# Rescheduling of the first-pair start-up, early layer norms, softmax scaling and end-of-attention PE work in a raw-Bass transformer block

A Trainium2 kernel in raw Bass, reviewed for correctness before it was run.

## The reference

~~~python
import numpy as np
import jax
import jax.numpy as jnp
def _softmax(x, axis=-1):
    return jax.nn.softmax(x, axis=axis)
def _gelu(x):
    return jax.nn.gelu(x, approximate=True)
def _silu(x):
    return jax.nn.silu(x)
def _sigmoid(x):
    return jax.nn.sigmoid(x)
def _layernorm(x, axis=-1, eps=1e-05):
    m = jnp.mean(x, axis=axis, keepdims=True)
    v = jnp.var(x, axis=axis, keepdims=True)
    return (x - m) / jnp.sqrt(v + eps)
def _scatter_add(tgt, idx, src, axis=0):
    return tgt.at[idx].add(src)
def _segment_sum(src, seg, n):
    return jax.ops.segment_sum(src, seg, n)
kernel_name = 'mk_seq_preln_d1_jaxref_r8_a2981b'
def setup_inputs(seed: int=0):
    np.random.seed(seed)
    _w = jnp.asarray
    def _L0_attn_setup():
        import jax, jax.numpy as jnp
        import numpy as np
        D_K, D_MODEL, NUM_HEADS = (64, 128, 16)
        def _xavier(key, shape):
            fan_in, fan_out = (shape[-2], shape[-1])
            limit = float(np.sqrt(6.0 / (fan_in + fan_out)))
            return jax.random.uniform(key, shape, jnp.float32, -limit, limit)
        key = jax.random.key(seed)
        kx, kq, kk, kv, ko = jax.random.split(key, 5)
        x = jax.random.normal(kx, (2, 256, D_MODEL), dtype=jnp.float32)
        w_q = _xavier(kq, (NUM_HEADS, D_MODEL, D_K))
        w_k = _xavier(kk, (NUM_HEADS, D_MODEL, D_K))
        w_v = _xavier(kv, (NUM_HEADS, D_MODEL, D_K))
        w_o = _xavier(ko, (NUM_HEADS * D_K, D_MODEL))
        return {'x': x, 'w_q': w_q, 'w_k': w_k, 'w_v': w_v, 'w_o': w_o}
    _L0_attn_in = _L0_attn_setup()
    def _L0_ffn_setup():
        import math
        import jax, jax.numpy as jnp
        import numpy as np
        B, S, D, F, E = (8, 256, 128, 512, 8)
        CAPACITY_FACTOR = 1.0
        key = jax.random.key(seed)
        k1, k2, k3, k4 = jax.random.split(key, 4)
        x = jax.random.normal(k1, (B, S, D), dtype=jnp.float32)
        Wr = jax.random.normal(k2, (D, E), dtype=jnp.float32) * (1.0 / math.sqrt(D))
        W1 = jax.random.normal(k3, (E, D, F), dtype=jnp.float32) * (1.0 / math.sqrt(D))
        W2 = jax.random.normal(k4, (E, F, D), dtype=jnp.float32) * (1.0 / math.sqrt(F))
        return {'x': x, 'Wr': Wr, 'W1': W1, 'W2': W2}
    _L0_ffn_in = _L0_ffn_setup()
    _d = {'L0_attn_x': _L0_attn_in['x'], 'L0_attn_w_q': _L0_attn_in['w_q'], 'L0_attn_w_k': _L0_attn_in['w_k'], 'L0_attn_w_v': _L0_attn_in['w_v'], 'L0_attn_w_o': _L0_attn_in['w_o'], 'L0_ffn_Wr': _L0_ffn_in['Wr'], 'L0_ffn_W1': _L0_ffn_in['W1'], 'L0_ffn_W2': _L0_ffn_in['W2']}
    _x0 = _d['L0_attn_x']
    _d['L0_attn_x'] = jax.random.normal(jax.random.fold_in(jax.random.key(seed), 1), (4, 1024, 128), dtype=_x0.dtype)
    del _x0
    return _d
def reference(L0_attn_x, L0_attn_w_q, L0_attn_w_k, L0_attn_w_v, L0_attn_w_o, L0_ffn_Wr, L0_ffn_W1, L0_ffn_W2):
    def _L0_attn_ref(x, w_q, w_k, w_v, w_o):
        import jax, jax.numpy as jnp
        import numpy as np
        D_K, D_MODEL, NUM_HEADS = (64, 128, 16)
        def _xavier(key, shape):
            fan_in, fan_out = (shape[-2], shape[-1])
            limit = float(np.sqrt(6.0 / (fan_in + fan_out)))
            return jax.random.uniform(key, shape, jnp.float32, -limit, limit)
        scale = 1.0 / jnp.sqrt(jnp.asarray(D_K, dtype=jnp.float32))
        q = jnp.einsum('bsd,hdk->bhsk', x, w_q)
        k = jnp.einsum('bsd,hdk->bhsk', x, w_k)
        v = jnp.einsum('bsd,hdk->bhsk', x, w_v)
        scores = jnp.einsum('bhqk,bhmk->bhqm', q, k) * scale
        weights = jax.nn.softmax(scores, axis=-1)
        z = jnp.einsum('bhqm,bhmk->bhqk', weights, v)
        b, h, s, dk = z.shape
        z = jnp.transpose(z, (0, 2, 1, 3)).reshape(b, s, h * dk)
        z = jnp.einsum('bse,ed->bsd', z, w_o)
        return x + z
    def _L0_ffn_ref(x, Wr, W1, W2):
        import math
        import jax, jax.numpy as jnp
        import numpy as np
        B, S, D, F, E = (8, 256, 128, 512, 8)
        CAPACITY_FACTOR = 1.0
        b, s, d = x.shape
        t = b * s
        cap = max(math.ceil(t * CAPACITY_FACTOR / E), 1)
        xf = x.reshape(t, d)
        probs = jax.nn.softmax(xf.astype(jnp.float32) @ Wr, axis=-1)
        eidx = jnp.argmax(probs, axis=-1)
        p_tok = jnp.take_along_axis(probs, eidx[:, None], axis=1)[:, 0]
        onehot = jax.nn.one_hot(eidx, E, dtype=jnp.int32)
        rank_all = jnp.cumsum(onehot, axis=0) - onehot
        rank = jnp.take_along_axis(rank_all, eidx[:, None], axis=1)[:, 0]
        keep = rank < cap
        slot = jnp.where(keep, rank, cap)
        dispatch = jnp.zeros((E, cap + 1), dtype=jnp.int32).at[eidx, slot].set(jnp.arange(t, dtype=jnp.int32))
        valid = jnp.zeros((E, cap + 1), dtype=bool).at[eidx, slot].set(keep)
        dispatch = dispatch[:, :cap]
        valid = valid[:, :cap]
        xe = xf[dispatch]
        h = jnp.maximum(jnp.einsum('ecd,edf->ecf', xe, W1), 0.0)
        ye = jnp.einsum('ecf,efd->ecd', h, W2)
        pe = p_tok[dispatch]
        ye = ye * (pe * valid.astype(ye.dtype))[:, :, None]
        y = jnp.zeros((t, d), dtype=x.dtype).at[dispatch.reshape(-1)].add(ye.reshape(E * cap, d).astype(x.dtype))
        return y.reshape(b, s, d)
    x = L0_attn_x
    x = x + _L0_attn_ref(_layernorm(x, axis=-1), L0_attn_w_q, L0_attn_w_k, L0_attn_w_v, L0_attn_w_o)
    x = x + _L0_ffn_ref(_layernorm(x, axis=-1), L0_ffn_Wr, L0_ffn_W1, L0_ffn_W2)
    return x
_drawn_inputs = setup_inputs
def setup_inputs(seed=0):
    import zlib
    import numpy as np
    out = dict(_drawn_inputs(seed))
    spreads = {}
    factors = {}
    for name, (base, spread) in spreads.items():
        noise = np.random.default_rng([zlib.crc32(name.encode()), seed]).standard_normal(out[name].shape)
        drawn = base * np.exp(spread * noise) if base else spread * noise
        out[name] = jnp.asarray(drawn.astype(out[name].dtype))
    for name, factor in factors.items():
        out[name] = (out[name] * factor).astype(out[name].dtype)
    return out
~~~

## The kernel before

This version passed the check below.

Parts that the change does not touch are left out, as marked.

~~~python
from contextlib import ExitStack
import concourse.bass as bass
from concourse import mybir
F32 = mybir.dt.float32
F32R = mybir.dt.float32r
I32 = mybir.dt.int32
U32 = mybir.dt.uint32
BF16 = mybir.dt.bfloat16
ALU = mybir.AluOpType
ACT = mybir.ActivationFunctionType
AX_X = mybir.AxisListType.X
P = 128
HALF = 512
EPS = 1e-5
OCTS = 4
def block_kernel(nc, x_in, w_q, w_k, w_v, w_o, w_r, w_1, w_2, out):
    B, S, D = x_in.shape
    H, _, DK = w_q.shape
    E, _, F = w_1.shape
    T = B * S
    TT = T // P
    QT = S // P
    KT = S // P
    HT = HALF // P
    PAIRS = B * H // 2
    HALVES = 2 * PAIRS
    HP = H // 2
    CAP = -(-T // E)
    FC = F // P
    ST = CAP // P
    SCALE = 1.0 / float(DK) ** 0.5
    KC = DK + 1
    UNITS = 2 * KT
# ... lines 34 to 40 left out
    W = 2 * D + 2
    slots_d = nc.dram_tensor("tokens_by_slot", (E * CAP, W), F32, kind="Internal").ap()
    out_rows = out.rearrange("b s d -> (b s) d")
    with ExitStack() as ctx:
        def sb(name, shape, dt=F32):
            return ctx.enter_context(nc.sbuf_tensor(name, shape, dt))
        def sem(name):
            return ctx.enter_context(nc.semaphore(name))
# ... lines 49 to 66 left out
        with ExitStack() as later:
            def sb_later(name, shape, dt=F32):
                return later.enter_context(nc.sbuf_tensor(name, shape, dt))
# ... lines 70 to 87 left out
        V = [sb(f"V{i}", [P, KT * P]) for i in range(2)]
# ... lines 89 to 95 left out
        XE = min(E, KT * S // (ST * W))
# ... lines 97 to 104 left out
        ps_w = ctx.enter_context(nc.psum_tensor("ps_w", [P, 2 * S], F32))
        ps_m = [ctx.enter_context(nc.psum_tensor(f"ps_m{i}", [P, S], F32)) for i in range(2)]
# ... lines 107 to 206 left out
        end_sums = [lent_qk, ps_z]
        end_turns = [lent_qk, lent_max]
        def down_bank(e, st):
            if e == E - 1:
                return [lent_out, lent_max, ps_s[2], lent_turn][st][:, 0:P]
            return [ps_z, lent_out][e % 2][:, st * P:(st + 1) * P]
        def qk_bank(j, use):
            return {(1, 0): ps_s[1], (1, 2): lent_turn}.get((j, use), lent_qk)
        first_k = [ps_m[0][:, g * HALF:(g + 1) * HALF] for g in range(2)]
        first_q = [ps_m[1][:, 0:HALF], ps_s[0]]
        first_keys = ring[:, 0:S]
        first_rest_k, first_rest_q = (a[:, :].bitcast(F32R) for a in acc)
        block = ctx.enter_context(nc.Block())
        LAST_BY_PE = 2
        CLEAR_FROM, CLEARED = 3, 2 * P
        LAST = PAIRS - 1
        def joint(j):
            return j < LAST - 1
        def sums_no(j, h):
# ... lines 226 to 235 left out
        SPLIT_IN = {0: 0}
        SPLIT_IN.update((HP * b - 2, b) for b in range(1, B))
        def early(j, ahead):
            return j + ahead if 1 <= j + ahead < B else None
        ROUTE_FROM = PAIRS - 9
# ... lines 241 to 244 left out
        ROUTED = [(b, 0, QT) for b in range(B - 1)] + [(B - 1, g * HT, HT) for g in range(2)]
# ... lines 246 to 257 left out
        def _(sp):
            for g in range(2):
                sp.dma_start(x2[:, g * HALF:(g + 1) * HALF].rearrange("p (n d) -> p n d", d=D),
                             x_t[0][:, g * HT:(g + 1) * HT, :]).then_inc(x_loaded[0] if g else x_first, 16)
            def load_tokens(b):
                sp.dma_start(x2[:, b * S:(b + 1) * S].rearrange("p (n d) -> p n d", d=D),
# ... lines 264 to 283 left out
            def place_first():
                own = [slice(0, DK), slice(DK, P)]
                sp.wait_ge(first_cast, 4)
                for p in range(2):
                    sp.dma_start(keysB[0][p][0:DK, :].bitcast(F32),
                                 keysA[0][p][own[p], :].bitcast(F32)).then_inc(first_placed[0], 16)
                for g in range(2):
                    c = slice(g * HALF, (g + 1) * HALF)
                    sp.wait_ge(first_cast, 6 + 2 * g)
                    for p in range(2):
                        sp.dma_start(queriesA[0][p][own[1 - p], c].bitcast(F32),
                                     queriesA[0][p][own[p], c].bitcast(F32)).then_inc(first_placed[g], 16)
                    if g == 0:
                        sp.wait_ge(first_low, 2)
                        sp.dma_start(queriesB[0][1][0:DK, c].bitcast(F32),
                                     first_rest_q[own[1], c].bitcast(F32)).then_inc(first_placed[g], 16)
                        sp.wait_ge(first_key_low, 4)
                        for p in range(2):
# ... lines 302 to 304 left out
                    else:
                        sp.wait_ge(first_low, 4)
                        sp.dma_start(queriesB[0][1][0:DK, c].bitcast(F32),
                                     first_rest_q[own[1], c].bitcast(F32)).then_inc(first_placed[g], 16)
            def place(j, par, use):
                half, p = divmod(use, 2)
# ... lines 311 to 316 left out
                if use < 3:
                    sp.dma_start(keysA[par][p][hi, c].bitcast(F32), k).then_inc(high_placed[s], 16)
                sp.dma_start(queriesA[par][p][hi, c].bitcast(F32), q).then_inc(high_placed[s], 16)
                sp.dma_start(queriesA[par][p][lo, c].bitcast(F32), q).then_inc(high_placed[s], 16)
                sp.dma_start(keysB[par][p][0:DK, c].bitcast(F32), k).then_inc(high_placed[s], 16)
                sp.wait_ge(qk_low, 4 * (j - 1) + use + 1)
# ... lines 323 to 363 left out
            def store_residual(b):
                if b < B - 1:
                    sp.wait_ge(wo_added, 2 * HP * (b + 1))
                else:
                    sp.wait_ge(end_added, QT)
                sp.dma_start(out_t[b], x2[:, b * S:(b + 1) * S].rearrange("p (n d) -> p n d", d=D)
                             ).then_inc(residual_stored, 16)
# ... lines 371 to 381 left out
            for b in range(B):
                sp.wait_ge(scattered[b], 16 * QT)
            for e in range(E):
                if e >= XE:
# ... lines 386 to 391 left out
        def _(pool):
# ... lines 393 to 397 left out
            pool.iota(iota_e, pattern=[[0, QT], [1, E]], base=0, channel_multiplier=0,
                      allow_small_or_imprecise_dtypes=True).then_inc(consts, 1)
            pool.wait_ge(consts, 3)
            for n in range(4):
# ... lines 402 to 406 left out
            def then(ins):
                steps[0] += 1
                ins.then_inc(root_chain, 1)
                pool.wait_ge(root_chain, steps[0])
            def inverse_root(n):
                v, y, t = (roots[:, n, k, :] for k in range(3))
                pool.wait_ge(moments_ready, 2 * n + 2)
# ... lines 414 to 423 left out
                pool.tensor_scalar(t, t, -1.0, 0.0, ALU.mult, ALU.add).then_inc(root_ready, 1)
            def residual(b):
                pool.wait_ge(h_ready, 2 * b + 2)
                at = x2[:, b * S:(b + 1) * S].rearrange("p (t d) -> p t d", d=D)
# ... lines 428 to 436 left out
            def number_rows(b):
                if b == 0:
                    pool.wait_ge(slots_cleared, 16 * (E * CAP // CLEARED))
                if b >= 2:
                    pool.wait_ge(scattered[b - 2], 16 * QT)
                pool.iota(rows[b % 2][:, :, W - 1].bitcast(I32), pattern=[[P, QT]], base=b * S,
                          channel_multiplier=1).then_inc(row_numbers, 1)
            def scatter(u, tiles):
                b, t0, nt = ROUTED[u]
                pool.wait_ge(row_numbers, b + 1)
# ... lines 447 to 449 left out
                for t in tiles:
                    i = b * QT + t
                    pool.indirect_dma_start(
                        out=slots_d, in_=rows[b % 2][:, t, :], in_offset=None,
                        out_offset=bass.IndirectOffsetOnAxis(ap=scatter_at[:, i:i + 1].bitcast(U32), axis=0),
                        bounds_check=E * CAP - 1, oob_is_err=False).then_inc(scattered[b], 16)
            def split_low_weights(j, par):
                pool.wait_ge(w_high_split, j - 1)
# ... lines 458 to 472 left out
                    before = acc[h][:, :]
                pool.tensor_tensor(acc[h][:, :], before, P_both(kt), ALU.add).then_inc(summed, 1)
            def pair(j, par, b):
                for h in range(2):
                    for kt in range(1, KT - LAST_BY_PE if known(j, LAST) and h == 1 else KT):
                        if (h, kt) == (0, 4) and not known(j, LAST - 1, LAST):
                            split_low_weights(j + 2, par)
                        if j in SPLIT_IN and kt == (3 if known(j, 0) and h == 1 else 5):
                            split_low_tokens(SPLIT_IN[j], h)
                        if early(j, 1) is not None and (h, kt) == (1, 1):
                            inverse_root(early(j, 1))
                        if early(j, 0) is not None and (h, kt) == (0, 5):
                            residual(early(j, 0))
                        if routed(j, "a") is not None and (h, kt) == (1, 5):
                            inverse_root(B + routed(j, "a"))
                        if routed(j, "b") is not None and (h, kt) == (0, 3):
                            number_rows(routed(j, "b"))
                        if known(j, LAST) and (h, kt) == (0, 3):
                            number_rows(B - 1)
                        if routed(j, "d") is not None and h == 1 and kt % 2 == 1:
                            scatter(routed(j, "d"), [kt // 2])
                        if routed(j, "e") is not None and (h, kt) == (0, 1):
                            scatter(routed(j, "e"), range(4, QT))
                        add_up(j, h, kt)
            in_order(pool, pair)
# ... lines 498 to 500 left out
            for e in range(E):
                for n in range(ST):
                    pool.wait_ge(ye_ready, e * ST + n + 1)
                    pool.indirect_dma_start(
                        out=out_rows, in_=ye[e % 2][:, n * D:(n + 1) * D], in_offset=None,
                        out_offset=bass.IndirectOffsetOnAxis(ap=xe(e)[:, n, W - 1:W].bitcast(U32), axis=0),
                        bounds_check=T - 1, oob_is_err=False).then_inc(stored[e % 2], 16)
        @block.scalar
        def _(act):
            def copy_hT(b, g):
                n = 2 * b + g
                act.wait_ge(h_turned, n + 1)
# ... lines 513 to 533 left out
            def normalise(n, b, g, tile, done):
# ... lines 535 to 539 left out
                ins.then_inc(done, 1)
            def first_norm(b, g):
                if b >= 2:
                    act.wait_ge(residual_ready, b - 1)
# ... lines 544 to 565 left out
            def cast_first(done, bank, to, c):
                act.wait_ge(qk_done, done)
                for p, r in enumerate((slice(0, DK), slice(DK, P))):
                    act.activation(to[0][p][r, c], bank[r, :], ACT.Copy).then_inc(first_cast, 1)
            def cast_qk(j, par, use):
                s = use % 2
                bank = qk_bank(j, use)
                if not (known(j, 1) and use < 2):
                    act.wait_ge(high_placed[s], (112 if s else 128) * (j - 1) + 64 * (use // 2))
                    act.wait_ge(qk_low, 4 * (j - 1) + use - 1)
                act.wait_ge(qk_done, 4 * j + use + 1)
# ... lines 577 to 582 left out
            def split_high_tokens(b, g):
# ... lines 584 to 587 left out
                act.activation(h_high[:, c], hT[:, at:at + HALF], ACT.Copy).then_inc(high_split, 1)
            def copy_v(j, par, half, bank):
                act.wait_ge(v_done, 2 * j + half + 1)
                act.activation(V[par][:, half * HALF:(half + 1) * HALF], bank,
                               ACT.Copy).then_inc(v_copied, 1)
            def copy_max(j, h, bank):
                act.wait_ge(c_turned, 2 * j + h + 1)
                act.activation(mxt[h][:, :], bank[0:2 * HT, 0:P], ACT.Copy).then_inc(c_copied, 1)
            def copy_z(j, h):
                act.wait_ge(pv_done, 2 * (2 * j + h) + 2)
                if j >= 2:
                    act.wait_ge(wo_done, out_no(j - 2, h))
                act.activation(z[j % 2][h][:, :], ps_z[:, :], ACT.Copy).then_inc(z_copied, 1)
            def copy_sums_out(j, h):
                act.wait_ge(sums_done, sums_no(j, h))
# ... lines 603 to 610 left out
            def unit(j, oct, k):
# ... lines 612 to 616 left out
                act.wait_ge(scores_ready, 2 * UNITS * j + 8 * oct + k + 1)
                act.activation(P_tile(kt, p), ps_s[k % 3][:, :], ACT.Exp, scale=SCALE).then_inc(exp_done, 1)
            def pair(j, par, b):
                nxt = 1 - par
                last = known(j, LAST)
                for oct in range(OCTS):
# ... lines 623 to 639 left out
                    unit(j, oct, 4)
                    if oct in (0, 2) and not last:
                        copy_v(j + 1, nxt, oct // 2, lent_out)
                    if known(j, 0) and oct == 0:
                        cast_qk(1, 1, 2)
                    if oct == 1:
                        copy_max(j, 1, lent_max)
                    if oct == 3 and not last:
                        copy_max(j + 1, 0, lent_max)
                    if early(j, 0) is not None and oct in (1, 2):
                        copy_hT(early(j, 0), oct - 1)
                    if routed(j, "c") is not None and oct < 2:
                        copy_h2T(routed(j, "c"), oct)
                    for k in range(5, 8):
                        unit(j, oct, k)
                    if oct == 0 and not known(j, LAST - 1, LAST):
                        split_high_weights(j + 2, par)
                    if j in SPLIT_IN and oct in (0, 2):
                        split_high_tokens(SPLIT_IN[j], oct // 2)
                    if early(j, 1) is not None and oct == 3:
                        first_norm(early(j, 1), 0)
                    if early(j, 0) is not None and oct == 0:
                        first_norm(early(j, 0), 1)
                    if CLEAR_FROM <= j < CLEAR_FROM + E * CAP // CLEARED // OCTS:
                        clear_slots(OCTS * (j - CLEAR_FROM) + oct)
                    if routed(j, "b") is not None and oct >= 2:
                        second_norm(routed(j, "b"), oct - 2)
                    if routed(j, "c") is not None and oct < 2:
                        copy_sums(routed(j, "c"), oct)
                    if routed(j, "c") is not None and oct == 3:
                        shares(routed(j, "c"))
            first_half, second_half = slice(0, HALF), slice(HALF, S)
            cast_first(1, first_k[0], keysA, first_half)
            cast_first(2, first_k[1], keysA, second_half)
            cast_first(3, first_q[0], queriesA, first_half)
            for g in range(2):
                act.activation(first_keys[:, g * HALF:(g + 1) * HALF], first_k[g], ACT.Copy).then_inc(first_copied, 1)
            copy_max(0, 0, lent_max)
            cast_first(4, first_q[1], queriesA, second_half)
            cast_qk(1, 1, 0)
            copy_v(0, 0, 0, ps_s[2])
            copy_v(0, 0, 1, ps_z)
            in_order(act, pair)
            act.wait_ge(logits_done, B - 1)
            end_copy(0, 0)
            end_copy(0, 1)
            copy_z(LAST, 1)
            copy_sums(B - 1, 0)
            end_norm(0)
            shares(B - 1)
            copy_sums_out(LAST, 1)
# ... lines 691 to 719 left out
        def _(dve):
            dve.memset(ident[:, :], 1.0).then_inc(dve_consts, 1)
            dve.memset(upper[:, :], 1.0).then_inc(dve_consts, 1)
            dve.memset(ones[:, :], 1.0).then_inc(dve_consts, 1)
# ... lines 724 to 743 left out
            def first_moments(b, g):
                dve.wait_ge(x_first if (b, g) == (0, 0) else x_loaded[b], 16)
                find_moments(b, b, g)
            def inverse_root(n, c):
                v, y, t = (roots[:, n, k, c] for k in range(3))
                dve.wait_ge(moments_ready, 2 * n + -(-c.stop // HT))
                then(dve.tensor_scalar(v, moments[:, n, c, 1], EPS, None, ALU.add))
                then(dve.tensor_scalar(y.bitcast(I32), v.bitcast(I32), -0.5, float(0x5F3759DF), ALU.mult, ALU.add))
                for _ in range(3):
                    then(newton(v, y, t))
            def first_norm(g):
                for t in range(g * HT, (g + 1) * HT):
                    ins = dve.tensor_scalar(h_tok(0)[:, t, :], x2[:, t * D:(t + 1) * D], moments[:, 0, t, 0:1],
# ... lines 757 to 806 left out
            def find_shares(u):
# ... lines 808 to 812 left out
                dve.reciprocal(rows[b % 2][:, t0:t0 + nt, 2 * D], total).then_inc(index_ready, 1)
            def low_qk(j, use):
                s = use % 2
                if not (j == 1 and use < 2):
                    dve.wait_ge(low_placed[s], 32 * (2 * (j - 1) + use // 2))
                dve.wait_ge(qk_cast, 4 * (j - 1) + use + 1)
                dve.tensor_tensor(qk_rest[s][:, :], qk_bank(j, use), qk_high[s][:, :].bitcast(F32),
                                  ALU.subtract).then_inc(qk_low, 1)
            def low_first(cast, bank, high, rest, c):
                for p, r in enumerate((slice(0, DK), slice(DK, P))):
                    dve.wait_ge(first_cast, cast + p + 1)
                    dve.tensor_tensor(rest[p][r, c], bank[r, :], high[0][p][r, c].bitcast(F32),
                                      ALU.subtract).then_inc(first_low, 1)
            def reduce_max(v, h, qt, p, banks=0):
                dve.wait_ge(m_done[p], v + 1)
                dve.tensor_reduce(mxw[h][:, p * HT + qt:p * HT + qt + 1], ps_v[banks][p], AX_X, ALU.max).then_inc(maxed, 1)
            def recip(j, h, quarter):
                c = slice(quarter * P, (quarter + 1) * P)
                dve.wait_ge(sums_copied, sums_no(j, h))
                dve.reciprocal(sums[:, c], sums[:, c]).then_inc(recip_done, 1)
            def scale_z(j, h):
                if joint(j):
                    dve.wait_ge(spread[h], 64 * (j + 1))
# ... lines 836 to 845 left out
            def end_half(h):
# ... lines 847 to 855 left out
                for k in range(2):
                    tiles = range(h * HT + 2 * k, h * HT + 2 * k + 2)
                    dve.wait_ge(end_out, HT if h == 0 else tiles[-1] + 1)
                    for t in tiles:
                        c = slice((t - h * HT) * P, (t - h * HT + 1) * P)
# ... lines 861 to 896 left out
            def pair(j, par, b):
                nxt = 1 - par
                first, last = known(j, 0), known(j, LAST)
                for oct in range(OCTS):
                    v = 8 * j + 6 + 2 * oct
                    h, qt = (1, 2) if oct == 0 else (0, 2 * oct - 2) if oct < 3 else (1, 0)
                    if not (last and oct >= 2):
                        vh, vqt = ((1, 1), (1, 3), (0, 1), (0, 3))[oct]
                        reduce_max(v - 1, vh, vqt, 1)
                        reduce_max(v - 1, vh, vqt, 0)
                    if oct == 0 and j >= 2:
                        scale_z(j - 2, 1)
                    if oct == (0 if last else 3) and not first:
                        scale_z(j - 1, 0)
                    if oct == 2 and last:
                        scale_z(j - 1, 1)
                    if oct == 1 and not first:
                        recip(j - 1, 1, 0)
                    if oct == 3 and known(j, LAST - 1):
                        recip(j, 0, 0)
                    if last and oct == 3:
                        end_half(0)
                    if first and oct == 0:
                        low_qk(1, 1)
                    if oct < 2 and not last:
                        low_qk(j + 1, 2 + oct)
                    if oct >= 2 and not known(j, LAST - 1, LAST):
                        low_qk(j + 2, oct - 2)
                    if outputs(j, oct) is not None:
                        add_out(*outputs(j, oct), lent_out)
                    if oct == 1 and not first:
                        recip(j - 1, 1, 1)
                    if oct == 3 and known(j, LAST - 1):
                        recip(j, 0, 1)
                    if routed(j, "c") is not None and oct == 2:
                        choose(routed(j, "c"), lent_turn)
                    if routed(j, "d") is not None and oct == 0:
                        find_slots(routed(j, "d"), lent_turn)
                    if not (last and oct >= 1):
                        if oct in (1, 3) and not (first and oct == 1):
                            dve.wait_ge(c_turned, 2 * j + (1 if oct == 1 else 2))
                        reduce_max(v, h, qt, 1)
                        reduce_max(v, h, qt, 0)
                    if oct == 1 and not first:
                        recip(j - 1, 1, 2)
                        recip(j - 1, 1, 3)
                    if oct == 3 and known(j, LAST - 1):
                        recip(j, 0, 2)
                        recip(j, 0, 3)
                    if early(j, 1) is not None and oct in (0, 2):
                        first_moments(early(j, 1), oct // 2)
                    if routed(j, "a") is not None and oct in (0, 2):
                        second_moments(routed(j, "a"), oct // 2)
                    if routed(j, "c") is not None and oct == 2:
                        add_totals(routed(j, "c"))
                    if routed(j, "d") is not None and oct == 0:
                        find_shares(routed(j, "d"))
            first_half, second_half = slice(0, HALF), slice(HALF, S)
            low_first(4, first_q[0], queriesA, [queriesB[0][0], first_rest_q], first_half)
            for v in range(4):
                for p in (1, 0):
                    reduce_max(v, 0, v, p, 1 - v % 2)
            low_first(6, first_q[1], queriesA, [queriesB[0][0], first_rest_q], second_half)
            low_qk(1, 0)
            for p in (1, 0):
                reduce_max(4, 1, 0, p)
            in_order(dve, pair)
            end_root(0)
            end_root_done(0)
            choose(B - 1, lent_out)
            end_shift(B - 1)
            add_totals(B - 1)
            find_slots(B - 1, lent_out)
            find_shares(B - 1)
            end_half(1)
            end_root(1)
# ... lines 973 to 1010 left out
                if e + 1 < E:
                    low_tokens(e + 1)
                if e == E - 2:
                    finish(E - 3)
            finish(E - 1)
        @block.tensor
        def _(pe):
            pe.wait_ge(consts, 3)
            pe.wait_ge(dve_consts, 4)
            def spin(times):
                for _ in range(times):
                    pe.matmul(ps_z[:, 0:P], ident[:, :], ident[:, :], start=True, stop=True)
            def turn_h(b, g):
                pe.wait_ge(h_ready, 2 * b + g + 1)
                for i in range(HT):
                    mm = pe.transpose(turn_bank(b, g)[:, i * P:(i + 1) * P], h_tok(b)[:, HT * g + i, :], ident[:, :])
                mm.then_inc(h_turned, 1)
            def project_qk(j, par, use, b):
                half, p = divmod(use, 2)
                w, c = slice(p * P, (p + 1) * P), slice(half * HALF, (half + 1) * HALF)
                bank = qk_bank(j, use)
# ... lines 1032 to 1040 left out
                mm.then_inc(qk_done, 1)
            def project_v(j, par, half, b, bank):
                pe.wait_ge(w_loaded[par], 48 * (j // 2) + 48)
                for i in range(HT):
# ... lines 1045 to 1048 left out
            def project_first(w, c, bank):
                pe.wait_ge(w_loaded[0], 48)
                pe.matmul(bank, wst[0][:, w], hT[:, c], start=True, stop=True).then_inc(qk_done, 1)
            def max_scores(v, par, h, qt, banks=0):
                at = h * HALF + qt * P
                if v >= 4:
# ... lines 1055 to 1064 left out
            def highs_placed(j):
                pe.wait_ge(high_placed[0], 128 * j)
                pe.wait_ge(high_placed[1], 112 * j - 48)
                pe.wait_ge(key_direct, j)
            def later_highs_placed(j):
                pe.wait_ge(high_placed[1], 112 * j)
            def operands_placed(j):
                if j == 0:
                    pe.wait_ge(first_placed[0], 16 * 7)
                    pe.wait_ge(first_low, 4)
                    pe.wait_ge(qk_low, 1)
                    pe.wait_ge(keys_filled, 4)
                else:
                    for s in range(2):
                        pe.wait_ge(low_placed[s], 64 * j)
            def turn_max(j, h, bank):
                pe.wait_ge(maxed, 8 * (2 * j + h) + 8)
                pe.transpose(bank[0:2 * HT, 0:P], mxw[h][:, :], ident[:, :]).then_inc(c_turned, 1)
            def scores(j, par, oct, k):
                h, kt, p = oct // 2, 4 * (oct % 2) + k // 2, k % 2
# ... lines 1085 to 1095 left out
                c = slice(h * HALF, (h + 1) * HALF)
                t = slice(kt * P, (kt + 1) * P)
                pe.matmul(ps_s[k % 3][:, :], keysA[par][p][:, t], queriesA[par][p][:, c], start=True, stop=False)
                pe.matmul(ps_s[k % 3][:, :], keysB[par][p][:, t], queriesB[par][p][:, c], start=False,
                          stop=True).then_inc(scores_ready, 1)
            def values(j, par, oct):
                h = oct // 2
                if oct == 0:
                    pe.wait_ge(v_copied, 2 * j + 2)
                if oct % 2 == 0 and not (known(j, 0) and oct == 0):
                    pe.wait_ge(z_copied, 2 * j + h)
                for i in range(4):
                    kt = 4 * (oct % 2) + i
                    pe.wait_ge(exp_done, 2 * UNITS * j + 8 * oct + 2 * i + 2)
                    for p in range(2):
                        mm = pe.matmul(ps_z[p * DK:(p + 1) * DK, :],
                                       V[par][:, kt * P + p * DK:kt * P + (p + 1) * DK], P_tile(kt, p),
                                       start=(kt == 0), stop=(kt == KT - 1))
                mm.then_inc(pv_done, 1)
            def sums_by_pe(j, h, by_pe):
                for kt in range(KT - by_pe, KT):
                    for p in range(2):
                        pe.matmul(sums_bank(j, h)[p * DK:(p + 1) * DK, :], ones[:, :], P_tile(kt, p),
                                  start=(kt == KT - by_pe), stop=False)
            def softmax_sums(j, h, by_pe=0):
                bank = sums_bank(j, h)
                pe.wait_ge(summed, 7 * (2 * j + h) + 7 - by_pe)
                if joint(j):
                    for p in range(2):
                        for half in range(2):
                            at = p * DK + half * DK // 2
                            mm = pe.matmul(bank[at:at + DK // 2, :], ones[:, 0:DK // 2],
                                           acc[half][:, p * HALF:(p + 1) * HALF], start=True, stop=True)
# ... lines 1129 to 1143 left out
            def turn_h2(b, g):
# ... lines 1145 to 1147 left out
                mm.then_inc(h2_turned, 1)
            def make_logits(u, bank, tiles):
                b, t0, nt = ROUTED[u]
                pe.wait_ge(wr_loaded, 16)
                if b < B - 1:
                    pe.wait_ge(h2T_ready, 2 * b + 2)
                else:
                    if u == B:
                        pe.wait_ge(ranks_read, B)
                    pe.wait_ge(end_copied, (t0 + tiles[-1]) // 2 + 1)
                for t in tiles:
                    mm = pe.matmul(bank[:, t * E:(t + 1) * E], h2T[:, (t0 + t) * P:(t0 + t + 1) * P], wr[:, :],
# ... lines 1160 to 1162 left out
            def end_turn_sums(h):
# ... lines 1164 to 1168 left out
                mm.then_inc(sums_turned, 1)
            def end_project(h, tiles):
                pe.wait_ge(wo_loaded[LAST % 3], 16 * (LAST // 3) + 16)
                pe.wait_ge(z_copied, 2 * LAST + h + 1)
# ... lines 1173 to 1198 left out
                    mm = pe.matmul(made, ones_b[:, :], totals[:, w:w + 1, :].to_broadcast([P, nt, E]),
                                   start=False, stop=(w == u - 1), skip_group_check=True)
                mm.then_inc(ranks_done, 1)
            def pair(j, par, b):
                nxt = 1 - par
                first, last = known(j, 0), known(j, LAST)
                next_b, second_b = (j + 1) // HP, (j + 2) // HP
                for oct in range(OCTS):
                    all_out = 16 * j + 12 + 4 * oct
                    turn = (early(j, 0), oct - 1) if early(j, 0) is not None and oct in (1, 2) else None
                    c = routed(j, "c")
                    for k in range(3):
                        if k == 2 and oct == 1 and not first:
                            pe.wait_ge(sums_copied, sums_no(j - 1, 1))
                        if k == 2 and oct == 3 and known(j, LAST - 1):
                            pe.wait_ge(sums_copied, sums_no(j, 0))
                        scores(j, par, oct, k)
                    if not last and oct < 2:
                        pe.wait_ge(maxed, all_out - 1)
# ... lines 1218 to 1253 left out
                    if visits:
# ... lines 1255 to 1262 left out
                        if turn is not None:
                            pe.wait_ge(hT_ready, 2 * turn[0] + turn[1] + 1)
                        if c is not None and oct < 2:
                            pe.wait_ge(h2T_ready, 2 * c + oct + 1)
# ... lines 1267 to 1276 left out
                    def visit(v, second):
                        if oct == 0:
                            max_scores(v, par, 1, 2 + second)
                        elif oct < 3:
                            max_scores(v, nxt, 0, 2 * oct - 2 + second)
                        else:
                            max_scores(v, nxt, 1, second)
                    if visits:
                        visit(v, 0)
                    if last and oct == 3:
                        end_turn(0, 0)
                        end_turn(0, 1)
                    values(j, par, oct)
                    if oct == 0 and not first:
                        softmax_sums(j - 1, 1)
                    if oct == 2 and not joint(j):
                        softmax_sums(j, 0)
                    if visits:
                        visit(v + 1, 1)
            spin(16)
            for g in range(2):
                turn_h(0, g)
# ... lines 1299 to 1303 left out
            project_first(slice(0, P), first_half, first_q[0])
            pe.wait_ge(first_cast, 6)
            max_scores(0, 0, 0, 0, 1)
            pe.wait_ge(first_low, 2)
            pe.wait_ge(first_copied, 2)
            max_scores(1, 0, 0, 1)
            for v in range(2, 4):
                max_scores(v, 0, 0, v, 1 - v % 2)
            pe.wait_ge(maxed, 6)
            project_first(slice(0, P), second_half, first_q[1])
            turn_max(0, 0, lent_max)
            project_qk(1, 1, 0, 0)
            pe.wait_ge(first_cast, 8)
            pe.wait_ge(c_copied, 1)
            max_scores(4, 0, 1, 0)
            project_v(0, 0, 0, 0, ps_s[2])
            project_v(0, 0, 1, 0, ps_z)
            max_scores(5, 0, 1, 1)
            pe.wait_ge(v_copied, 2)
            pe.wait_ge(first_low, 4)
            in_order(pe, pair)
            pe.wait_ge(wo_added, 2 * LAST)
            make_logits(B - 1, lent_out, range(HT))
            sums_by_pe(LAST, 1, LAST_BY_PE)
            count_ranks(B - 1, lent_out)
            softmax_sums(LAST, 1, LAST_BY_PE)
            pe.wait_ge(end_copied, 2)
            end_project(1, range(2))
            end_turn_sums(1)
            end_project(1, range(2, HT))
            for k in range(2):
                end_turn(1, k)
                make_logits(B, lent_out, range(2 * k, 2 * k + 2))
            count_ranks(B, lent_out)
            spin(40)
            ps_t = [lent_qk, lent_turn]
            def turn_tokens(e):
                pe.wait_ge(xe_loaded[e % XE], 16 * (e // XE + 1))
                if e >= 2:
                    pe.wait_ge(xeT_ready, e - 1)
                for i in range(ST):
                    mm = pe.transpose(ps_t[e % 2][:, i * P:(i + 1) * P], xe(e)[:, i, 0:D], ident[:, :])
                mm.then_inc(xe_turned, 1)
            def down(e):
# ... lines 1348 to 1363 left out
            for e in range(E):
# ... lines 1365 to 1367 left out
                for c in range(FC):
# ... lines 1369 to 1374 left out
                    pe.matmul(ps_s[n % 2][:, :], w1_high[:, w], xeT_high[e % 2][:, :], start=False,
                              stop=True).then_inc(up_done, 1)
                if 1 <= e < E - 1:
                    down(e - 1)
# ... lines 1379 to 1381 left out
_INS = ["L0_attn_x", "L0_attn_w_q", "L0_attn_w_k", "L0_attn_w_v", "L0_attn_w_o", "L0_ffn_Wr", "L0_ffn_W1", "L0_ffn_W2"]
def kernel(**inputs):
# ... lines 1384 to 1389 left out
    for name in _INS:
        a = _np.ascontiguousarray(inputs[name])
        arrays[f"in_{name}"] = a
        args.append(nc.dram_tensor(f"in_{name}", a.shape, _mybir.dt.from_np(a.dtype), kind="ExternalInput").ap())
    shape = inputs["L0_attn_x"].shape
    args.append(nc.dram_tensor("out_0", shape, _mybir.dt.float32, kind="ExternalOutput").ap())
# ... lines 1396 to 1399 left out
~~~

## The change

The change shortens the start-up and evens out the engines' load. The second half of pair 0's first queries goes to `ps_z`, so that its low part can be computed inside pair 0, and the first max transpose and V projections move to free score banks. The layer norms of later batches and the inverse roots of the second norm run a little later, and DVE scales z after it has fed PE's max visits. At the end of attention PE gets filler work, namely split sums and extra spins, to stay warm while it waits.

~~~diff
--- before.py
+++ after.py
@@ -212,9 +212,9 @@
             return [ps_z, lent_out][e % 2][:, st * P:(st + 1) * P]
         def qk_bank(j, use):
             return {(1, 0): ps_s[1], (1, 2): lent_turn}.get((j, use), lent_qk)
         first_k = [ps_m[0][:, g * HALF:(g + 1) * HALF] for g in range(2)]
-        first_q = [ps_m[1][:, 0:HALF], ps_s[0]]
+        first_q = [ps_m[1][:, 0:HALF], ps_z]
         first_keys = ring[:, 0:S]
         first_rest_k, first_rest_q = (a[:, :].bitcast(F32R) for a in acc)
         block = ctx.enter_context(nc.Block())
         LAST_BY_PE = 2
@@ -478,14 +478,14 @@
                         if (h, kt) == (0, 4) and not known(j, LAST - 1, LAST):
                             split_low_weights(j + 2, par)
                         if j in SPLIT_IN and kt == (3 if known(j, 0) and h == 1 else 5):
                             split_low_tokens(SPLIT_IN[j], h)
-                        if early(j, 1) is not None and (h, kt) == (1, 1):
-                            inverse_root(early(j, 1))
-                        if early(j, 0) is not None and (h, kt) == (0, 5):
-                            residual(early(j, 0))
-                        if routed(j, "a") is not None and (h, kt) == (1, 5):
-                            inverse_root(B + routed(j, "a"))
+                        if early(j, 0) is not None and (h, kt) == (0, 1):
+                            inverse_root(early(j, 0))
+                        if early(j, -1) is not None and (h, kt) == (0, 1):
+                            residual(early(j, -1))
+                        if routed(j, "b") is not None and (h, kt) == (0, 1):
+                            inverse_root(B + routed(j, "b"))
                         if routed(j, "b") is not None and (h, kt) == (0, 3):
                             number_rows(routed(j, "b"))
                         if known(j, LAST) and (h, kt) == (0, 3):
                             number_rows(B - 1)
@@ -645,22 +645,20 @@
                     if oct == 1:
                         copy_max(j, 1, lent_max)
                     if oct == 3 and not last:
                         copy_max(j + 1, 0, lent_max)
-                    if early(j, 0) is not None and oct in (1, 2):
-                        copy_hT(early(j, 0), oct - 1)
+                    if early(j, 0) is not None and oct >= 2:
+                        copy_hT(early(j, 0), oct - 2)
                     if routed(j, "c") is not None and oct < 2:
                         copy_h2T(routed(j, "c"), oct)
                     for k in range(5, 8):
                         unit(j, oct, k)
                     if oct == 0 and not known(j, LAST - 1, LAST):
                         split_high_weights(j + 2, par)
                     if j in SPLIT_IN and oct in (0, 2):
                         split_high_tokens(SPLIT_IN[j], oct // 2)
-                    if early(j, 1) is not None and oct == 3:
-                        first_norm(early(j, 1), 0)
-                    if early(j, 0) is not None and oct == 0:
-                        first_norm(early(j, 0), 1)
+                    if early(j, 0) is not None and oct < 2:
+                        first_norm(early(j, 0), oct)
                     if CLEAR_FROM <= j < CLEAR_FROM + E * CAP // CLEARED // OCTS:
                         clear_slots(OCTS * (j - CLEAR_FROM) + oct)
                     if routed(j, "b") is not None and oct >= 2:
                         second_norm(routed(j, "b"), oct - 2)
@@ -673,13 +671,13 @@
             cast_first(2, first_k[1], keysA, second_half)
             cast_first(3, first_q[0], queriesA, first_half)
             for g in range(2):
                 act.activation(first_keys[:, g * HALF:(g + 1) * HALF], first_k[g], ACT.Copy).then_inc(first_copied, 1)
-            copy_max(0, 0, lent_max)
             cast_first(4, first_q[1], queriesA, second_half)
+            copy_max(0, 0, ps_s[0])
+            copy_v(0, 0, 0, ps_s[2])
             cast_qk(1, 1, 0)
-            copy_v(0, 0, 0, ps_s[2])
-            copy_v(0, 0, 1, ps_z)
+            copy_v(0, 0, 1, ps_s[0])
             in_order(act, pair)
             act.wait_ge(logits_done, B - 1)
             end_copy(0, 0)
             end_copy(0, 1)
@@ -903,12 +901,8 @@
                     if not (last and oct >= 2):
                         vh, vqt = ((1, 1), (1, 3), (0, 1), (0, 3))[oct]
                         reduce_max(v - 1, vh, vqt, 1)
                         reduce_max(v - 1, vh, vqt, 0)
-                    if oct == 0 and j >= 2:
-                        scale_z(j - 2, 1)
-                    if oct == (0 if last else 3) and not first:
-                        scale_z(j - 1, 0)
                     if oct == 2 and last:
                         scale_z(j - 1, 1)
                     if oct == 1 and not first:
                         recip(j - 1, 1, 0)
@@ -917,8 +911,9 @@
                     if last and oct == 3:
                         end_half(0)
                     if first and oct == 0:
                         low_qk(1, 1)
+                        low_first(6, first_q[1], queriesA, [queriesB[0][0], first_rest_q], slice(HALF, S))
                     if oct < 2 and not last:
                         low_qk(j + 1, 2 + oct)
                     if oct >= 2 and not known(j, LAST - 1, LAST):
                         low_qk(j + 2, oct - 2)
@@ -936,8 +931,12 @@
                         if oct in (1, 3) and not (first and oct == 1):
                             dve.wait_ge(c_turned, 2 * j + (1 if oct == 1 else 2))
                         reduce_max(v, h, qt, 1)
                         reduce_max(v, h, qt, 0)
+                    if oct == 0 and j >= 2:
+                        scale_z(j - 2, 1)
+                    if oct == (0 if last else 3) and not first:
+                        scale_z(j - 1, 0)
                     if oct == 1 and not first:
                         recip(j - 1, 1, 2)
                         recip(j - 1, 1, 3)
                     if oct == 3 and known(j, LAST - 1):
@@ -955,12 +954,11 @@
             low_first(4, first_q[0], queriesA, [queriesB[0][0], first_rest_q], first_half)
             for v in range(4):
                 for p in (1, 0):
                     reduce_max(v, 0, v, p, 1 - v % 2)
-            low_first(6, first_q[1], queriesA, [queriesB[0][0], first_rest_q], second_half)
-            low_qk(1, 0)
             for p in (1, 0):
                 reduce_max(4, 1, 0, p)
+            low_qk(1, 0)
             in_order(dve, pair)
             end_root(0)
             end_root_done(0)
             choose(B - 1, lent_out)
@@ -1016,11 +1014,11 @@
         @block.tensor
         def _(pe):
             pe.wait_ge(consts, 3)
             pe.wait_ge(dve_consts, 4)
-            def spin(times):
+            def spin(times, bank=ps_z):
                 for _ in range(times):
-                    pe.matmul(ps_z[:, 0:P], ident[:, :], ident[:, :], start=True, stop=True)
+                    pe.matmul(bank[:, 0:P], ident[:, :], ident[:, :], start=True, stop=True)
             def turn_h(b, g):
                 pe.wait_ge(h_ready, 2 * b + g + 1)
                 for i in range(HT):
                     mm = pe.transpose(turn_bank(b, g)[:, i * P:(i + 1) * P], h_tok(b)[:, HT * g + i, :], ident[:, :])
@@ -1070,9 +1068,9 @@
                 pe.wait_ge(high_placed[1], 112 * j)
             def operands_placed(j):
                 if j == 0:
                     pe.wait_ge(first_placed[0], 16 * 7)
-                    pe.wait_ge(first_low, 4)
+                    pe.wait_ge(first_low, 2)
                     pe.wait_ge(qk_low, 1)
                     pe.wait_ge(keys_filled, 4)
                 else:
                     for s in range(2):
@@ -1101,8 +1099,10 @@
             def values(j, par, oct):
                 h = oct // 2
                 if oct == 0:
                     pe.wait_ge(v_copied, 2 * j + 2)
+                if oct == 0 and j == 0:
+                    pe.wait_ge(first_low, 4)
                 if oct % 2 == 0 and not (known(j, 0) and oct == 0):
                     pe.wait_ge(z_copied, 2 * j + h)
                 for i in range(4):
                     kt = 4 * (oct % 2) + i
@@ -1111,13 +1111,13 @@
                         mm = pe.matmul(ps_z[p * DK:(p + 1) * DK, :],
                                        V[par][:, kt * P + p * DK:kt * P + (p + 1) * DK], P_tile(kt, p),
                                        start=(kt == 0), stop=(kt == KT - 1))
                 mm.then_inc(pv_done, 1)
-            def sums_by_pe(j, h, by_pe):
-                for kt in range(KT - by_pe, KT):
+            def sums_by_pe(j, h, tiles):
+                for kt in tiles:
                     for p in range(2):
                         pe.matmul(sums_bank(j, h)[p * DK:(p + 1) * DK, :], ones[:, :], P_tile(kt, p),
-                                  start=(kt == KT - by_pe), stop=False)
+                                  start=(kt == KT - LAST_BY_PE), stop=False)
             def softmax_sums(j, h, by_pe=0):
                 bank = sums_bank(j, h)
                 pe.wait_ge(summed, 7 * (2 * j + h) + 7 - by_pe)
                 if joint(j):
@@ -1204,9 +1204,9 @@
                 first, last = known(j, 0), known(j, LAST)
                 next_b, second_b = (j + 1) // HP, (j + 2) // HP
                 for oct in range(OCTS):
                     all_out = 16 * j + 12 + 4 * oct
-                    turn = (early(j, 0), oct - 1) if early(j, 0) is not None and oct in (1, 2) else None
+                    turn = (early(j, 0), oct - 2) if early(j, 0) is not None and oct >= 2 else None
                     c = routed(j, "c")
                     for k in range(3):
                         if k == 2 and oct == 1 and not first:
                             pe.wait_ge(sums_copied, sums_no(j - 1, 1))
@@ -1282,12 +1282,12 @@
                         else:
                             max_scores(v, nxt, 1, second)
                     if visits:
                         visit(v, 0)
+                    values(j, par, oct)
                     if last and oct == 3:
                         end_turn(0, 0)
                         end_turn(0, 1)
-                    values(j, par, oct)
                     if oct == 0 and not first:
                         softmax_sums(j - 1, 1)
                     if oct == 2 and not joint(j):
                         softmax_sums(j, 0)
@@ -1310,33 +1310,36 @@
             for v in range(2, 4):
                 max_scores(v, 0, 0, v, 1 - v % 2)
             pe.wait_ge(maxed, 6)
             project_first(slice(0, P), second_half, first_q[1])
-            turn_max(0, 0, lent_max)
+            project_v(0, 0, 0, 0, ps_s[2])
+            turn_max(0, 0, ps_s[0])
+            pe.wait_ge(first_cast, 8)
+            max_scores(4, 0, 1, 0)
             project_qk(1, 1, 0, 0)
-            pe.wait_ge(first_cast, 8)
             pe.wait_ge(c_copied, 1)
-            max_scores(4, 0, 1, 0)
-            project_v(0, 0, 0, 0, ps_s[2])
-            project_v(0, 0, 1, 0, ps_z)
+            project_v(0, 0, 1, 0, ps_s[0])
             max_scores(5, 0, 1, 1)
             pe.wait_ge(v_copied, 2)
-            pe.wait_ge(first_low, 4)
             in_order(pe, pair)
+            sums_by_pe(LAST, 1, range(KT - LAST_BY_PE, KT - 1))
             pe.wait_ge(wo_added, 2 * LAST)
             make_logits(B - 1, lent_out, range(HT))
-            sums_by_pe(LAST, 1, LAST_BY_PE)
+            sums_by_pe(LAST, 1, range(KT - 1, KT))
             count_ranks(B - 1, lent_out)
             softmax_sums(LAST, 1, LAST_BY_PE)
             pe.wait_ge(end_copied, 2)
             end_project(1, range(2))
             end_turn_sums(1)
             end_project(1, range(2, HT))
+            spin(12, ps_s[2])
             for k in range(2):
                 end_turn(1, k)
                 make_logits(B, lent_out, range(2 * k, 2 * k + 2))
             count_ranks(B, lent_out)
-            spin(40)
+            spin(64)
+            pe.wait_ge(scattered[B - 1], 16 * QT)
+            spin(20)
             ps_t = [lent_qk, lent_turn]
             def turn_tokens(e):
                 pe.wait_ge(xe_loaded[e % XE], 16 * (e // XE + 1))
                 if e >= 2:
~~~

## The check

The check is the build for the chip, then a run in the instruction-level simulator with its race detector on. The run must end, and the outputs must be finite and agree with the reference within bounds. The ways it can end:

A. it passes
B. a data race: two accesses to the same memory (SBUF, PSUM or DRAM) that nothing orders, a PSUM bank conflict among them
C. a semaphore race: a wait that different increments can meet, or an increment or clear that is not ordered with a wait and can change what the wait sees
D. deadlock or hang: instructions wait on each other for ever, whether the build finds the cycle, the simulator stops, or the run times out
E. NaN or inf turns up in an output or on the way
F. wrong values: finite, but they differ from the reference by more than the check allows
G. a read of memory that was never written or still holds another tile's data, or an access out of bounds
H. the build refuses the kernel: no space, an operand or instruction that the hardware rules do not allow, or a check of the builder such as low-precision accumulation
I. the chip stops the program with an error

## The review, before the run

**Start-up banks.** `pe.wait_ge(maxed, 6)` covers both reduces of v = 0, 1 and 2, so the four `ps_w` banks are free before `project_first(..., first_q[1])` writes `ps_z` and `project_v(0, 0, 0, 0, ps_s[2])` writes its bank.
- `ps_s[0]` is written by `turn_max` and read by `copy_max`. PE then waits `c_copied` 1, `project_v(0, 0, 1, 0, ps_s[0])` rewrites it, and `v_copied` 2 frees it before pair 0.
- `ps_s[1]` is still guarded by `qk_low` 1.
- `max_scores(4)` needs `ps_m`. `turn_max` waited `maxed` 8, and the max no longer sits in `lent_max`, so the later `c_copied` wait is enough.

**Start-up order.** The increments match on both sides:
- `qk_done` is 4 after the query half and 5 after `project_qk(1,1,0)`.
- ACT runs cast 4, max, v0, qk, v1. PE produces q1, v0, turn, max 4, qk, v1. ACT's max copy needs only `turn_max`, and PE's wait for `first_cast` 8 needs only cast 4, so there is no cycle.
- DVE `reduce_max(4)` needs only `max_scores(4)`. `low_qk(1, 0)` follows it.

**`ps_z` and `first_low`.** DVE now reads `ps_z` in pair 0, oct 0. The first overwrite is `values(0, 0, 0)`, which waits `first_low` 4 (two increments per `low_first`).
- The low second-half queries are used by scores from oct 2, after that wait on PE.
- `low_first` comes after `low_qk(1, 1)` and before `low_qk(1, 2)`. The latter waits `low_placed[0]` 32, which needs SP past `place_first`, so the order is right.
- `cast_qk(1,1,1)` skips the placement waits, so `low_qk(1,1)` does not need SP to have finished `place_first`.

**Least trusted place.** SP's queue still stops at `sp.wait_ge(first_low, 4)`, and that count now depends on PE having passed pair 0's first scores. If SP places the max row of (0, 0) after this wait, everything stops. The seven increments of `first_placed[0]` are already accounted for. The left-out lines of the `g == 0` branch leave room for that placement before the `else`. This is likely but not visible.

**Early norms.** `early(j, -1)` gives 1, 2, 3 at j = 2, 3, 4, so each residual still runs once.
- Moments of batch b finish in pair b-1, and the pool root runs at (0, 1) of pair b. ACT norms follow in octs 0 and 1, PE turns and ACT copies in octs 2 and 3, and the residual runs in pair b+1.
- `first_norm(3)` waits `residual_ready` 2. Pool has issued residual(1) in pair 2, and even residual(2) comes at (0, 1) of pair 3, before any add-up that needs more of ACT.
- The first split of batch 1 is at j = 6, long after hT.
- The PE visit guard `hT_ready` uses the same `turn` tuple, so it moves with it.
- The second root at stage "b" (0, 1) precedes `second_norm` in octs 2 and 3.

**`scale_z`.** It now follows `add_out` in its oct, which would deadlock if that `add_out` consumed the same scaling. `lent_out` holds V in octs 0 and 2, so outputs fall in octs 1 and 3. The last pair's extra scalings in octs 0 and 2 fit outputs that trail by an oct or more. `outputs` is hidden, so some risk stays.

**Tail.**
- `sums_by_pe` starts its group at kt = 6 and continues at kt = 7 without a second start, with only a different bank written between. All exps were waited in `values`.
- The usual sums bank appears to be `ps_s[2]`, as the `sums_copied` waits before k = 2 suggest. It is free after oct 3, and again after `end_turn_sums(1)`, so `spin(12, ps_s[2])` fits unless hidden `end_project` uses it.
- `end_turn` after `values` has no reverse dependency.
- `scattered[B - 1]` reaches 16 × 8, and SP waits for the same total. The scatters need `count_ranks(B)`, which PE has already issued.

Arithmetic, shapes and dtypes are unchanged.

Chances: A 72%, B 8%, C 1%, D 13%, E 1%, F 3%, G 1%, H 0.5%, I 0.5%.

Forecast: A

## The result

The version passed the check. It also gave the right result on a Trainium2 chip.

## An earlier try

An earlier version of this change failed with a semaphore race:

~~~text
SemaphoreRace: PE (I-18949) waits for semaphore $189 scattered3 >= 80, which can be met by Pool (I-3583) (incremented it to 16), Pool (I-3586) (incremented it to 32), Pool (I-3589) (incremented it to 48), Pool (I-3592) (incremented it to 64), Pool (I-3599) (incremented it to 80) and also by Pool (I-3592) (incremented it to 64), Pool (I-3599) (incremented it to 80), Pool (I-3602) (incremented it to 96), Pool (I-3605) (incremented it to 112), Pool (I-3608) (incremented it to 128): on hardware the wait may pass after either.
~~~

From that version to this one:

~~~diff
--- before.py
+++ after.py
@@ -1330,23 +1330,21 @@
             pe.wait_ge(end_copied, 2)
             end_project(1, range(2))
             end_turn_sums(1)
             end_project(1, range(2, HT))
             spin(12, ps_s[2])
             for k in range(2):
                 end_turn(1, k)
                 make_logits(B, lent_out, range(2 * k, 2 * k + 2))
             count_ranks(B, lent_out)
-            spin(32)
-            for n in range(HT, QT):
-                pe.wait_ge(scattered[B - 1], 16 * n + 16)
-                spin(8)
-            spin(14)
+            spin(64)
+            pe.wait_ge(scattered[B - 1], 16 * QT)
+            spin(20)
             ps_t = [lent_qk, lent_turn]
             def turn_tokens(e):
                 pe.wait_ge(xe_loaded[e % XE], 16 * (e // XE + 1))
                 if e >= 2:
                     pe.wait_ge(xeT_ready, e - 1)
                 for i in range(ST):
                     mm = pe.transpose(ps_t[e % 2][:, i * P:(i + 1) * P], xe(e)[:, i, 0:D], ident[:, :])
                 mm.then_inc(xe_turned, 1)
             def down(e):
~~~

## Why

**The wait on the scatters.** This is the one place the runs decide.
- S is 1024 and P is 128, so QT = 8 and HT = 4. `scattered[B - 1]` is `scattered3`, and it receives eight scatters of 16 each, 128 in all.
- The earlier try had PE wait at `16 * n + 16` for n = 4 to 7, that is at 80, 96, 112 and 128. The report names the first: `scattered3 >= 80`. By the report, 80 can be made by the first five of the eight and also by the last five.
- The present version waits once, `pe.wait_ge(scattered[B - 1], 16 * QT)`. Only all eight together make 128, so the wait has one meaning.
- The Trainium skill, "DMA: Bandwidth & Descriptors", says why partial counts are ambiguous. A transfer's 16 arrives as separate engine completions, and transfers in flight together fill one another's count.
- The waits at 96 and 112 have the same flaw by count. No run reported them.
- The PE wait only paces `spin`. SP waits `16 * QT` for every batch itself, and PE's token reads wait on `xe_loaded`.

**`ps_z` in pair 0.** ACT casts the second query half from `ps_z`, and DVE subtracts from it.
- The next PE write is `values(0, 0, 0)`, which now waits `first_low` 4. Each `low_first` gives two increments, so 4 means both calls are finished.
- With `operands_placed` lowered to 2 and this new wait left out, nothing printed would order PE's write after DVE's read (not run).

**DVE order in pair 0.** In code order DVE runs `low_qk(1, 1)`, then `low_first(6, ...)`, then `low_qk(1, 2)`.
- The last waits `low_placed[0]` 32. That comes from placing pair 1, apparently after `place_first`, where SP waits `first_low` 4.
- With `low_first` behind `low_qk(1, 2)`, DVE would wait for SP at `low_placed[0]`, while SP waited at `first_low` for DVE's later `low_first` (not run).

**`first_rest_q`.** It is a view of `acc[1]`, and its second half is now written inside pair 0.
- Pool's half-0 sums use `acc[0]`. Its half-1 sums need exponentials of oct 2 scores, whose `queriesB[0][1]` columns SP copies out of `first_rest_q`.
- That chain orders the reuse if oct 2 scores wait for the copy. The wait is not printed.

**Start-up banks.** `maxed` 6 covers v = 0, 1, 2, hence the last use of the `ps_w` banks by the start-up max visits.
- `ps_s[0]` goes from `turn_max` to `copy_max`, then after `c_copied` 1 to the second V half, and after `v_copied` 2 to the scores.
- `max_scores(4)` may precede the `c_copied` wait because the max no longer sits in a lent bank.

**Split sums.** `start=(kt == KT - LAST_BY_PE)` is true at kt = 6 only. Had the second call kept a start computed from its own tile count, kt = 7 would have cleared the bits and overwritten kt = 6's sum. The two p blocks lie in different 32-partition quadrants, so their starts do not disturb each other.

**Norms.** Moments of batch b fall in pair b − 1, roots, norms and turns in pair b, and the residual in pair b + 1. The residual for batch 3 is thus in pair 4, long before batch 3's attention.

**Not settled.** The hidden parts of `end_project`, `end_turn_sums`, `outputs` and `scores` may carry part of the ordering. The pass shows that it holds, not which line holds it.

## On a chip

This version also gave the right result on a Trainium2 chip, so correctness there is not left to the simulator alone. The arrival order of completions can differ from run to run on a chip: the Trainium skill, "DMA: Bandwidth & Descriptors", describes increments landing engine by engine, and waiting for the full count makes that order irrelevant to this wait. Whether the spins keep PE warm or save time is shown by nothing printed.

## The review in hindsight

The forecast was right. For the tail wait, the deciding step was "`scattered[B - 1]` reaches 16 × 8, and SP waits for the same total." For pair 0 it was tying the `ps_z` overwrite to `first_low` 4 and checking that `low_first` stands before `low_qk(1, 2)`.

There are two gaps. The scatter count was used only to show that the wait can be met. The review did not say that 128 is also the only threshold with a single meaning among eight transfers in flight. The earlier try failed at a wait in this place with a lower threshold.

The review also passed over `first_rest_k, first_rest_q = (a[:, :].bitcast(F32R) for a in acc)`. With `low_first` moved into pair 0, DVE writes a buffer in which Pool later accumulates half 1, so that reuse needed its own line of argument. The place named as least trusted, SP's stop at `first_low` 4, was a sensible choice and held.

## What to carry to other kernels

When several DMAs in flight increment one semaphore, compare each wait's threshold with the count the semaphore reaches once every transfer that can be in flight at the wait has landed. Where no wait orders the uncounted transfers behind the counted ones, a smaller multiple of 16 can be met by different sets of them and does not say which have landed; the check reports that even when the wait merely paces filler work. When a producer moves later, past a wait that used to cover it, look for the new wait in front of the next overwrite of its source, and check that no engine waits, before the moved step, on something that needs it.
